# A change to a kernel

A Trainium2 kernel in Tile. Each change is traced through the code before it is run; then its result is given, and at the end why.

## The inputs

From the reference program:

~~~python
kernel_name = 'mk_conv_attn_hybrid_d4_conv_nchw256_880e36'
~~~

The reference program's inputs, by name, type and shape:

~~~text
x: float32 [2, 256, 48, 48]
L0_conv_ln_g: float32 [256]
L0_conv_ln_b: float32 [256]
L0_conv_pos_scale: float32 [1]
L0_conv_in_proj_w: float32 [1024, 256]
L0_conv_out_proj_w: float32 [256, 512]
L0_conv_conv_w_f: float32 [512, 4]
L0_conv_conv_b_f: float32 [512]
L0_conv_xproj_w_f: float32 [48, 512]
L0_conv_dtproj_w_f: float32 [512, 16]
L0_conv_dtproj_b_f: float32 [512]
L0_conv_A_log_f: float32 [512, 16]
L0_conv_D_f: float32 [512]
L0_conv_conv_w_b: float32 [512, 4]
L0_conv_conv_b_b: float32 [512]
L0_conv_xproj_w_b: float32 [48, 512]
L0_conv_dtproj_w_b: float32 [512, 16]
L0_conv_dtproj_b_b: float32 [512]
L0_conv_A_log_b: float32 [512, 16]
L0_conv_D_b: float32 [512]
L1_conv_Wqkv: float32 [256, 768]
L1_conv_bqkv: float32 [768]
L1_conv_dw_w: float32 [256, 1, 3, 3]
L1_conv_dw_b: float32 [256]
L1_conv_Wproj: float32 [256, 256]
L1_conv_bproj: float32 [256]
L1_conv_bn1_g: float32 [256]
L1_conv_bn1_b: float32 [256]
L1_conv_bn1_m: float32 [256]
L1_conv_bn1_v: float32 [256]
L1_conv_alpha1: float32 [1]
L1_conv_Wfc1: float32 [256, 2048]
L1_conv_bfc1: float32 [2048]
L1_conv_Wfc2: float32 [2048, 256]
L1_conv_bfc2: float32 [256]
L1_conv_bn2_g: float32 [256]
L1_conv_bn2_b: float32 [256]
L1_conv_bn2_m: float32 [256]
L1_conv_bn2_v: float32 [256]
L1_conv_alpha2: float32 [1]
L2_attn_W_embed: float32 [3, 768, 256]
L2_attn_b_embed: float32 [3, 768]
L2_attn_W_out: float32 [256, 768]
L2_attn_b_out: float32 [256]
L2_ffn_W_gat: float32 [256, 16]
L2_ffn_att_src: float32 [4, 4]
L2_ffn_att_dst: float32 [4, 4]
L2_ffn_b_gat: float32 [16]
L2_ffn_ln_gamma: float32 [16]
L2_ffn_ln_beta: float32 [16]
L2_ffn_W1: float32 [4, 256, 512]
L2_ffn_b1: float32 [4, 512]
L2_ffn_W2: float32 [4, 512, 256]
L2_ffn_b2: float32 [4, 256]
L2_ffn_edge_index: int32 [2, 1048576]
L3_attn_q_weight: float32 [256, 256]
L3_ffn_gate_w: float32 [256, 8]
L3_ffn_gate_b: float32 [8]
L3_ffn_w1: float32 [8, 256, 1024]
L3_ffn_b1: float32 [8, 1024]
L3_ffn_w2: float32 [8, 1024, 256]
L3_ffn_b2: float32 [8, 256]
~~~

## The kernel

This version passes the check below. Parts that the changes do not touch are left out, as marked.

~~~python
from contextlib import ExitStack
from itertools import chain, islice
import numpy as np
import concourse.bass as bass
import concourse.tile as tile
from concourse import bass_isa, mybir
from concourse._compat import with_exitstack
from concourse.masks import make_identity
F32 = mybir.dt.float32
I32 = mybir.dt.int32
BF16 = mybir.dt.bfloat16
AF = mybir.ActivationFunctionType
ALU = mybir.AluOpType
AX = mybir.AxisListType
PSUM = bass.MemoryType.PSUM
DRAM = bass.MemoryType.DRAM
P = 128
NB, C, HH, WW = 2, 256, 48, 48
L = HH * WW
T = NB * L
NT = T // P
W = 384
NCH = L // W
# ... lines 24 to 37 left out
class Env:
    def __init__(self, ctx, tc, p):
        nc = self.nc = tc.nc
        self.tc, self.p, self.n_pools = tc, p, 0
        const = ctx.enter_context(tc.tile_pool(name="const", bufs=1))
        self.const = const
        self.dram = ctx.enter_context(tc.tile_pool(name="dram", bufs=1, space=DRAM))
        self.vec = const.tile([P, _NV], F32, name="vec")
        nc.sync.dma_start(self.vec, p["vecs"])
        self.ident = const.tile([P, P], F32, name="ident")
# ... lines 48 to 55 left out
        self.xres = const.tile([P, 2, T], F32, name="xres")
        self.gmat = const.tile([P, P], F32, name="gmat")
        with tc.tile_pool(name="envw", bufs=1) as wp:
# ... lines 59 to 69 left out
def bc(ap, shape, axis):
    return ap.unsqueeze(axis).to_broadcast(shape)
def layernorm(E, wp, ps, src, dst, eps):
    nc = E.nc
    w = src.shape[2]
    half = wp.tile([P, w], F32, tag="ln_half", name="ln_half")
    nc.vector.tensor_tensor(half, src[:, 0, :], src[:, 1, :], ALU.add)
    yield
    mp = ps.tile([P, w], F32, tag="ln", name="ln_mean")
# ... lines 79 to 82 left out
    half = wp.tile([P, w], F32, tag="ln_half", name="ln_half")
    nc.vector.tensor_tensor(half, sq[:, 0, :], sq[:, 1, :], ALU.add)
    yield
    vp = ps.tile([P, w], F32, tag="ln", name="ln_var")
    nc.tensor.matmul(vp, lhsT=E.mean_c, rhs=half, start=True, stop=True)
    rs = wp.tile([P, w], F32, tag="ln_rs", name="ln_rs")
    nc.scalar.activation(rs, vp, AF.Sqrt, bias=E.eps[eps])
# ... lines 90 to 92 left out
def run(steps):
    for _ in steps:
        pass
def group_stats(E, wp, bank, b):
    nc = E.nc
    xb = E.xres[:, :, b * L : (b + 1) * L]
    gm, gr = E.gn[:, b, 0], E.gn[:, b, 1]
    mv = wp.tile([P, 2, 2], F32, tag="mv", name="mv")
    for k in range(2):
        st = wp.tile([P, NCH, 6], F32, tag="st", name="st")
        for c in range(NCH):
            nc.vector.bn_stats(st[:, c, :], xb[:, k, c * W : (c + 1) * W])
            yield
# ... lines 106 to 109 left out
    yield
    dv = wp.tile([P, 2], F32, tag="dv", name="dv")
    nc.vector.tensor_tensor(dv, mv[:, :, 0], gm, ALU.subtract)
# ... lines 113 to 117 left out
    yield
    nc.vector.reciprocal(gr, gr)
    yield
def load_x(E, b, c):
    xin = E.p["x"].rearrange("b (k p) n -> p b k n", p=P)
    E.nc.sync.dma_start(
        E.xres[:, :, b * L + c * W : b * L + (c + 1) * W], xin[:, b, :, c * W : (c + 1) * W]
    )
@with_exitstack
def layer0(ctx, E):
# ... lines 128 to 141 stand in the diff
    nc.sync.dma_start(w_in, p["in_proj_wT"].rearrange("(k p) m -> p k m", p=P))
    xi_d, z_d, yf_d = [], [], []
    edge = up.tile([P, DB, 3], F32, name="edge")
    nc.vector.memset(edge, 0.0)
    for b in range(NB):
        xi_d.append(E.dram.tile([P, DB, L + 6], F32, name=f"xi_d{b}"))
# ... lines 148 to 155 stand in the diff
        nc.sync.dma_start(pos, p["pos"].rearrange("(k p) n -> p k n", p=P)[:, :, c * W : (c + 1) * W])
        h = up.tile([P, 2, W], F32, tag="h", name="h")
        mp = hold()
        for k in range(2):
            nc.tensor.matmul(mp, lhsT=E.mean_c, rhs=src[:, k, :], start=k == 0, stop=k == 1)
        nc.vector.tensor_tensor(h, src, bc(mp, [P, 2, W], 1), ALU.subtract)
        sq = up.tile([P, 2, W], F32, tag="sq", name="sq")
        nc.scalar.activation(sq, h, AF.Square)
        yield
        vp = hold()
        for k in range(2):
            nc.tensor.matmul(vp, lhsT=E.mean_c, rhs=sq[:, k, :], start=k == 0, stop=k == 1)
        rs = up.tile([P, 2 * C], F32, tag="rs", name="rs")[:, :W]
        nc.scalar.activation(rs, vp, AF.Sqrt, bias=E.eps[1e-5])
        for k in range(2):
            nc.scalar.activation(
# ... lines 172 to 187 stand in the diff
                nc.tensor.matmul(
                    px, lhsT=w_in[:, k, m * P : (m + 1) * P], rhs=h[:, k, :],
                    start=k == 0, stop=k == 1,
                )
            xz = wp.tile([P, W], F32, tag="xz", name="xz")
            nc.scalar.copy(xz, px)
            if m < DB:
                nc.sync.dma_start(xi_d[b][:, m, 3 + c * W : 3 + (c + 1) * W], xz)
            else:
                nc.sync.dma_start(z_d[b][:, c, m - DB], xz)
            yield
    scanning = False
    first = project_in(0, 0)
    next(first)
    for b in range(NB):
        for c in range(NCH):
# ... lines 204 to 207 left out
    w_x, w_dt, nega, w_d = {}, {}, {}, {}
    for s in "fb":
        w_x[s] = big.tile([P, DB, 48], F32, name=f"w_x{s}")
        nc.sync.dma_start(w_x[s], p[f"xproj_wT_{s}"].rearrange("(k p) m -> p k m", p=P))
        w_dt[s] = big.tile([16, 512], F32, name=f"w_dt{s}")
# ... lines 213 to 219 stand in the diff
    w_out = big.tile([P, DB, C], F32, name="w_out")
    nc.sync.dma_start(w_out, p["out_proj_wT"].rearrange("(k p) m -> p k m", p=P))
    one = big.tile([P, 1], F32, name="one")
    nc.vector.memset(one, 1.0)
    state = big.tile([P, DB, NS], F32, name="state")
    w_cv = {}
    def taps(s):
        t = up.tile([P, DB * 4, P], F32, tag="w_cv", name="w_cv")
        for j in range(DB * 4):
            nc.scalar.activation(t[:, j, :], E.ident, AF.Copy, scale=E.v(f"conv_w_{s}", j, 1))
        return t
    def prepare(b, s, c, got):
        fwd = s == "f"
        t0 = c * W
        xw = up.tile([P, DB, W + 3], F32, tag="xw", name="xw")
        nc.sync.dma_start(xw, xi_d[b][:, :, t0 + (0 if fwd else 3) : t0 + W + (3 if fwd else 6)])
        if (b, s) not in w_cv:
            w_cv[b, s] = taps(s)
        yield
        xs = wp.tile([P, DB, W], F32, tag="xs", name="xs")
        for d in range(DB):
            px = hold()
            for k in range(4):
                o = k if fwd else 3 - k
# ... lines 244 to 247 left out
            nc.scalar.activation(xs[:, d, :], px, AF.Identity, bias=E.v(f"conv_b_{s}", d, 1))
            if d == 0:
                y = wp.tile([P, DB, W], F32, tag="y", name="y")
                if not fwd:
                    nc.sync.dma_start(y, z_d[b][:, c])
            yield
        nc.scalar.activation(xs, xs, AF.Silu)
        if not fwd:
            nc.scalar.activation(y, y, AF.Silu)
        yield
        pj = hold()
        for d in range(DB):
            nc.tensor.matmul(
                pj[:48, :], lhsT=w_x[s][:, d, :], rhs=xs[:, d, :], start=d == 0, stop=d == DB - 1
            )
        pr = wp.tile([48, W], F32, tag="pr", name="pr")
        nc.scalar.copy(pr, pj[:48, :])
# ... lines 265 to 271 stand in the diff
            nc.tensor.matmul(
                pd, lhsT=w_dt[s][:, d * P : (d + 1) * P], rhs=pr[0:16, :], start=True, stop=True
            )
            nc.scalar.activation(ex[:, d, :], pd, AF.Abs, bias=E.v(f"dt_b_{s}", d, 1))
            nc.scalar.activation(dt[:, d, :], pd, AF.Relu, bias=E.v(f"dt_b_{s}", d, 1))
            yield
        nc.scalar.activation(ex, ex, AF.Exp, scale=-1.0)
        dtu = wp.tile([P, DB, W], F32, tag="dtu", name="dtu")
        ln = up.tile([P, DB, W], F32, tag="ln", name="ln")
        nc.scalar.activation(dtu, ex, AF.Identity, bias=one)
        yield
# ... lines 283 to 302 stand in the diff
            for d in range(DB):
                nc.tensor.matmul(
                    po, lhsT=w_out[:, d, m * P : (m + 1) * P], rhs=y[:, d, :],
                    start=d == 0, stop=d == DB - 1,
                )
            xr = E.xres[:, m, b * L + c * W : b * L + (c + 1) * W]
            nc.vector.tensor_tensor(xr, xr, po, ALU.add)
            yield
    def head_products():
        DT, D = 6, 768
        for h, m, z in [(h, m, z) for h in range(3) for m in range(2) for z in range(2)]:
            w_eo = []
            for k in range(3):
                rows = slice((z * 3 + k) * P, (z * 3 + k + 1) * P)
                t = up.tile([P, 2, W], F32, tag=("pos", "h", "sq")[k], name="w_eo")
# ... lines 318 to 320 left out
                w_eo.append(t)
            yield
            pg = ps.tile([P, 2 * C], F32, tag="mm", name="pg")
# ... lines 324 to 327 left out
            if z == 0:
                part = up.tile([P, 2 * C], F32, tag="rs", name="part")
                nc.scalar.copy(part, pg)
# ... lines 331 to 333 left out
            yield
            pu = ps.tile([P, 2 * C], F32, tag="mm", name="pu")
# ... lines 336 to 344 left out
                nc.vector.tensor_copy(ub, pu[:, 0:2])
            else:
                nc.vector.tensor_tensor(ub, ub, pu[:, 0:2], ALU.add)
                nc.vector.tensor_tensor(ub[:, 1:2], ub[:, 1:2], E.v("b_out", m, 1), ALU.add)
# ... lines 349 to 355 stand in the diff
                held[n] = wp.tile([P, GN, W], F32, tag=n, name=n)
# ... lines 357 to 376 stand in the diff
                else:
                    nc.vector.tensor_tensor(y[:, d, :], yp[d], y[:, d, :], ALU.mult)
        at = 0
        for q, (d0, g, d) in enumerate(groups):
# ... lines 381 to 387 stand in the diff
                )
                if not fwd:
# ... lines 390 to 435 stand in the diff
            for _ in steps:
                pass
        return begun
    order = [
        (b, s, i, i if s == "f" else NCH - 1 - i) for b in range(NB) for s in "fb" for i in range(NCH)
    ]
    for steps in (first, project_in(0, 1)):
        for _ in steps:
            pass
# ... lines 445 to 451 stand in the diff
    heads = head_products()
    for i, (b, s, step, c) in enumerate(order):
        now, ready = ready, []
# ... lines 455 to 463 stand in the diff
            beside.append((group_stats(E, up, lambda: hold()[:, 0:2], 0), 15, 32))
        begun = scan(step, beside, begun, ready, *now)
        after = project_out(b, c, now[4]) if s == "b" else None
    for _ in after:
        pass
def same_block(E, wp, out, bits, value):
    nc = E.nc
    row = wp.tile([P, P], I32, tag="sb_row", name="sb_row")
    nc.gpsimd.iota(row, pattern=[[0, P]], base=0, channel_multiplier=1)
    nc.vector.tensor_single_scalar(row, row, bits, ALU.logical_shift_right)
    col = wp.tile([P, P], I32, tag="sb_col", name="sb_col")
    nc.gpsimd.iota(col, pattern=[[1, P]], base=0, channel_multiplier=0)
    nc.vector.tensor_single_scalar(col, col, bits, ALU.logical_shift_right)
    nc.vector.tensor_tensor(out, row, col, ALU.is_equal)
    nc.vector.tensor_scalar(out, out, value, None, ALU.mult)
def normalize_piece(E, wp, ps, c, eps=1e-5):
    cs = slice(c * W, (c + 1) * W)
    yield from layernorm(E, wp, ps, E.xres[:, :, cs], E.xn[:, :, cs], eps)
@with_exitstack
def layer1(ctx, E, edges):
    nc, tc, p = E.nc, E.tc, E.p
    HD, NTB = 32, L // P
    big = ctx.enter_context(tc.tile_pool(name="l1big", bufs=1))
    wp = ctx.enter_context(tc.tile_pool(name="l1w", bufs=2))
    gp = ctx.enter_context(tc.tile_pool(name="l1edge", bufs=1))
    lw = ctx.enter_context(tc.tile_pool(name="l1ln", bufs=1))
# ... lines 490 to 515 left out
    ps = ctx.enter_context(tc.tile_pool(name="l1ps", bufs=3, space=PSUM))
# ... lines 517 to 522 left out
            run(group_stats(E, wp, lambda: ps.tile([P, 2], F32, tag="mm", name="pg"), b))
# ... lines 524 to 530 left out
    for b in range(NB):
# ... lines 532 to 535 left out
            pk = ps.tile([P, 512], F32, tag="mm", name="pk")
# ... lines 537 to 555 left out
                pq = ps.tile([P, W], F32, tag="mm", name="pq")
# ... lines 557 to 563 left out
                pi = ps.tile([P, W], F32, tag="mm", name="pi")
# ... lines 565 to 589 left out
                pp = ps.tile([P, W], F32, tag="mm", name="pp")
# ... lines 591 to 603 left out
        def mlp(c, t1, midway, norm):
# ... lines 605 to 608 left out
                    pf = ps.tile([P, W], F32, tag="mm", name="pf")
# ... lines 610 to 617 left out
            ready = up(0)
            for g in range(16 // FG):
                hid = ready
                if g + 1 < 16 // FG:
                    ready = up(g + 1)
# ... lines 623 to 645 left out
        for c in range(NCH):
# ... lines 647 to 649 left out
            following = []
# ... lines 651 to 663 left out
def layer2_attn(ctx, E):
# ... lines 665 to 668 left out
    scale = C**-0.5
    big = ctx.enter_context(tc.tile_pool(name="l2big", bufs=1))
# ... lines 671 to 676 left out
    wp = ctx.enter_context(tc.tile_pool(name="l2w", bufs=2))
    ps = ctx.enter_context(tc.tile_pool(name="l2ps", bufs=3, space=PSUM))
    pss = ctx.enter_context(tc.tile_pool(name="l2pss", bufs=2, space=PSUM))
    psn = ctx.enter_context(tc.tile_pool(name="l2psn", bufs=1, space=PSUM))
    for b in range(NB):
# ... lines 682 to 685 left out
            tp = ps.tile([P, C], F32, tag="mm", name="tp")
# ... lines 687 to 689 left out
        for h in range(NH):
# ... lines 691 to 694 left out
                    pq = ps.tile([P, HW2], F32, tag="mm", name="pq")
# ... lines 696 to 724 left out
                    tp = ps.tile([P, 3, P], F32, tag="mm", name="tp")
# ... lines 726 to 737 left out
                    po = ps.tile([P, HW2], F32, tag="mm", name="po")
# ... lines 739 to 744 left out
            for m in range(2):
                for g in range(2):
                    o = t0 + h * S + g * HW2
                    py = ps.tile([P, HW2], F32, tag="mm", name="py")
# ... lines 749 to 757 left out
                    xr = E.xres[:, m, o : o + HW2]
                    nc.gpsimd.tensor_tensor(xr, xr, y, ALU.add)
LOW = -1e30
class Edges:
# ... lines 762 to 764 left out
    def __init__(self, ctx, E):
# ... lines 766 to 768 left out
        keep = ctx.enter_context(tc.tile_pool(name="gkept", bufs=1))
# ... lines 770 to 876 left out
def target_maxima(E, edges, t_src, taken, best):
    nc, tc = E.nc, E.tc
    H, F = 4, t_src.shape[1]
# ... lines 880 to 883 left out
        tc.tile_pool(name="gmax", bufs=1) as wp,
        tc.tile_pool(name="gmaxps", bufs=2, space=PSUM) as ps,
    ):
# ... lines 887 to 889 left out
        with tc.For_i(0, n_taken, 1):
# ... lines 891 to 895 left out
            for q in range(NT // QT):
# ... lines 897 to 899 left out
                with tc.For_i(0, EP, 1) as j:
# ... lines 901 to 908 left out
                    nc.gpsimd.indirect_dma_start(
                        out=gs, out_offset=None, in_=t_src[:, :],
                        in_offset=bass.IndirectOffsetOnAxis(ap=sidx, axis=0),
# ... lines 912 to 928 left out
def decode(nc, wp, bits, sidx, didx):
    nc.vector.tensor_scalar(sidx, bits, 13, 0x1FFF, ALU.logical_shift_right, ALU.bitwise_and)
    nc.vector.tensor_scalar(sidx, sidx, -1.0, float(T - 1), ALU.mult, ALU.add)
    none = wp.tile(list(bits.shape), F32, tag="none", name="none")
# ... lines 933 to 935 left out
def add_edges(E, pools, keys, t_src, t_dst, lo_row, hi_row, fp, beside=None):
    nc = E.nc
    H, X, F, HI = 4, 4, 20, NT
# ... lines 939 to 952 left out
    got = []
    for q in range(n // GQ):
        gs = cp.tile([P, GQ, F], F32, tag="gs", name="gs")
        gd = cp.tile([P, GQ, 2 * H], F32, tag="gd", name="gd")
        for j in range(GQ):
            o = q * GQ + j
            nc.gpsimd.indirect_dma_start(
                out=gs[:, j, :], out_offset=None, in_=t_src[:, :],
                in_offset=bass.IndirectOffsetOnAxis(ap=sidx[:, o : o + 1], axis=0),
            )
            nc.gpsimd.indirect_dma_start(
                out=gd[:, j, :], out_offset=None, in_=t_dst[:, :],
                in_offset=bass.IndirectOffsetOnAxis(ap=didx[:, o : o + 1], axis=0),
# ... lines 966 to 999 left out
def graph_scores(E, xn, g, edges, beside, n_beside):
    nc, tc, p = E.nc, E.tc, E.p
    H, X, F, HI = 4, 4, 20, NT
    DUMMY = T
    with ExitStack() as ctx:
        keep = ctx.enter_context(tc.tile_pool(name="gkeep", bufs=1))
# ... lines 1006 to 1011 left out
        with tc.tile_pool(name="gnode", bufs=1) as wp:
# ... lines 1013 to 1090 left out
            none = wp.tile([1, 2 * H], F32, name="none")
# ... lines 1092 to 1094 left out
        def behind_gathers():
            done = 0
# ... lines 1097 to 1142 left out
        with tc.tile_pool(name="gsc", bufs=1) as wp:
# ... lines 1144 to 1193 left out
def layer2_ffn(ctx, E, edges):
    nc, tc, p = E.nc, E.tc, E.p
    NX, FT = 4, 4
    AHEAD, BESIDE, EARLY = 2, 6, 8
    big = ctx.enter_context(tc.tile_pool(name="l2fbig", bufs=1))
    xn = E.xn
    w1 = big.tile([P, NX, 2, 512], F32, name="w1")
    w2 = big.tile([P, NX, FT, C], F32, name="w2")
# ... lines 1202 to 1204 left out
    b2 = big.tile([NX, C], F32, name="b2")
# ... lines 1206 to 1211 left out
    wp = ctx.enter_context(tc.tile_pool(name="l2fw", bufs=2))
    ps = ctx.enter_context(tc.tile_pool(name="l2fps", bufs=2, space=PSUM))
    pso = ctx.enter_context(tc.tile_pool(name="l2fpo", bufs=1, space=PSUM))
    with (
        tc.tile_pool(name="l2fln", bufs=2) as lw,
        tc.tile_pool(name="l2fpl", bufs=2, space=PSUM) as psl,
# ... lines 1218 to 1224 left out
            ph = ps.tile([P, W], F32, tag="mm", name="ph")
# ... lines 1226 to 1247 left out
    def pieces(a, b):
# ... lines 1249 to 1258 left out
    def weights(c):
        tp = psg.tile([NX, W], F32, tag="gp", name="tp")
        for j in range(W // P):
            nc.tensor.transpose(tp[:, j * P : (j + 1) * P], g[:, c * (W // P) + j, :], E.ident)
        gT = late.tile([NX, W], F32, tag="gT", name="gT")
        nc.vector.tensor_copy(gT, tp)
        return gT
# ... lines 1266 to 1269 left out
    def join(c):
        gT = weights(c)
        xr = E.xres[:, :, c * W : (c + 1) * W]
# ... lines 1273 to 1277 left out
    def later(c, norms):
        gT = weights(c)
        po = [pso.tile([P, W], F32, tag=f"po{m}", name=f"po{m}") for m in range(2)]
        for m in range(2):
            nc.tensor.matmul(
                po[m], lhsT=b2[:, m * P : (m + 1) * P], rhs=gT, start=True, stop=False
            )
        for e in range(NX):
            gp = spread(gT, e)
            for hid in hidden(c, e):
                next(norms, None)
            nc.vector.tensor_tensor(hid, hid, bc(gp, [P, FT, W], 1), ALU.mult)
            for m in range(2):
                for f in range(FT):
                    nc.tensor.matmul(
                        po[m], lhsT=w2[:, e, f, m * P : (m + 1) * P], rhs=hid[:, f, :],
                        start=False, stop=e == NX - 1 and f == FT - 1,
                    )
        for m in range(2):
            xr = E.xres[:, m, c * W : (c + 1) * W]
            nc.vector.tensor_tensor(xr, xr, po[m], ALU.add)
    n_late = T // W - EARLY
    joined = 0
    for i in range(n_late):
        done = [EARLY + i - 1] if i else []
        while joined * n_late < EARLY * (i + 1):
            join(joined)
            done.append(joined)
            joined += 1
        norms = chain.from_iterable(normalize_piece(E, late, psn, c) for c in done)
        later(EARLY + i, norms)
        run(norms)
class Gate:
    NX, CAP, JT, TG = 8, 720, 6, 3
    def __init__(self, E, keep, wp):
        nc, p = E.nc, E.p
        self.JP = JP = self.CAP // self.JT
        self.NJ = NJ = self.NX * self.JT
# ... lines 1316 to 1322 stand in the diff
        nc.sync.dma_start(self.tg[:, :, P:], p["m_gate_w"].rearrange("(k p) e -> p k e", p=P))
        nc.vector.tensor_copy(self.tg[:, :, :P], bc(E.ident, [P, 2, P], 1))
        self.lg = wp.tile([P, NT, NX], F32, name="lg")
        self.gsum = wp.tile([P, NX], F32, name="gsum")
# ... lines 1327 to 1329 left out
        ids_i = wp.tile([P, P], I32, name="ids_i")
# ... lines 1331 to 1333 left out
        part_i = wp.tile([P, 1], I32, name="part_i")
# ... lines 1335 to 1341 left out
        tid_i = wp.tile([P, NT], I32, name="tid_i")
# ... lines 1343 to 1345 left out
        self.before = wp.tile([P, NX], F32, name="before")
        nc.vector.memset(self.before, 0.0)
        self.table = wp.tile([JP, 2, NJ], F32, name="table")
    def sums(self, E, ps):
        nc = E.nc
        nc.vector.tensor_tensor(self.both, self.tg[:, 0, P:], self.tg[:, 1, P:], ALU.add)
        gp = ps.tile([P, self.NX], F32, tag="ln", name="gp")
        nc.tensor.matmul(gp, lhsT=self.ones, rhs=self.both, start=True, stop=True)
        nc.vector.tensor_copy(self.gsum, gp)
    def take(self, E, c, lw, psl):
        nc = E.nc
        TG, NX = self.TG, self.NX
# ... lines 1358 to 1373 left out
        rs = lw.tile([P, TG], F32, tag="gate_rs", name="gate_rs")
# ... lines 1375 to 1391 left out
    def place(self, E, a, b, ps):
        nc = E.nc
        NX, CAP, JT, JP, NJ = self.NX, self.CAP, self.JT, self.JP, self.NJ
        ids, ones = self.ids, self.ones
        n = b - a
        bs = slice(a, b)
# ... lines 1398 to 1400 left out
            def tile(shape, dtype, name, tag=None, bufs=None):
                if shape[1] != n:
                    return self.wp.tile(shape, dtype, tag=tag, name=name, bufs=bufs)
                most = [shape[0], NT // NB] + list(shape[2:])
                return self.wp.tile(most, dtype, tag=tag, name=name)[:, :n]
# ... lines 1406 to 1420 left out
        idx = wp.tile([P, n], F32, tag="idx", name="idx")
# ... lines 1422 to 1437 left out
        nc.vector.tensor_tensor(run, run, tot, ALU.subtract)
        nc.vector.tensor_tensor(run, run, pp, ALU.add)
        nc.vector.tensor_tensor(run, run, oh, ALU.mult)
        pos = wp.tile([P, n], F32, tag="pos", name="pos")
        nc.vector.tensor_reduce(pos, run, AX.X, ALU.add)
        nc.vector.tensor_scalar(pos, pos, -1.0, None, ALU.add)
        hi = wp.tile([P, n], F32, tag="hi", name="hi")
        nc.vector.tensor_scalar(hi, pos, float(JP), None, ALU.is_ge)
        for k in range(2, JT):
            nc.vector.scalar_tensor_tensor(hi, pos, float(k * JP), hi, ALU.is_ge, ALU.add)
        lo = wp.tile([P, n], F32, tag="lo", name="lo")
        nc.vector.scalar_tensor_tensor(lo, hi, float(-JP), pos, ALU.mult, ALU.add)
        nc.vector.scalar_tensor_tensor(hi, idx, float(JT), hi, ALU.mult, ALU.add)
        over = wp.tile([P, n], F32, tag="over", name="over")
        nc.vector.tensor_scalar(over, pos, float(CAP), float(NX * CAP), ALU.is_ge, ALU.mult)
        nc.vector.tensor_tensor(hi, hi, over, ALU.add)
        rhs = wp.tile([P, n, 2, NJ], F32, tag="rhs", name="rhs")
        table = [P, n, NJ]
        nc.vector.tensor_tensor(
            rhs[:, :, 0, :], bc(ids[:, :NJ], table, 1), bc(hi, table, 2), ALU.is_equal
        )
        nc.vector.tensor_tensor(rhs[:, :, 1, :], rhs[:, :, 0, :], bc(share, table, 2), ALU.mult)
        nc.vector.tensor_tensor(
            rhs[:, :, 0, :], rhs[:, :, 0, :], bc(self.tid[:, bs], table, 2), ALU.mult
        )
        tb = ps.tile([JP, 2, NJ], F32, tag="ln", name="tb")
        for i in range(n):
            ol = wp.tile([P, JP], F32, tag="ol", name="ol", bufs=3)
            nc.vector.tensor_scalar(ol, ids[:, :JP], lo[:, i : i + 1], None, ALU.is_equal)
            nc.tensor.matmul(tb, lhsT=ol, rhs=rhs[:, i], start=i == 0, stop=i == n - 1)
        if a == 0:
            nc.vector.tensor_copy(self.table, tb)
        else:
            nc.vector.tensor_tensor(self.table, self.table, tb, ALU.add)
# ... lines 1472 to 1480 stand in the diff
    MT = L // P
    xn = E.xn
    with (
        tc.tile_pool(name="l3big", bufs=1) as big,
        tc.tile_pool(name="l3w", bufs=3) as wp,
        tc.tile_pool(name="l3tok", bufs=2) as tok,
        tc.tile_pool(name="l3lw", bufs=2) as lw,
        tc.tile_pool(name="l3ln1", bufs=1) as ln1,
        tc.tile_pool(name="l3ps", bufs=2, space=PSUM) as ps,
        tc.tile_pool(name="l3po", bufs=3, space=PSUM) as pso,
    ):
# ... lines 1492 to 1495 left out
        gate.sums(E, psl)
        behind = normalize_piece(E, ln1, psl, T // W - 1)
        for b in range(NB):
            t0 = b * L
            xtok = tok.tile([P, MT, C], F32, tag="xtok", name="xtok")
            for i in range(MT):
                tp = ps.tile([P, C], F32, tag="mm", name="tp")
                for k in range(2):
                    nc.tensor.transpose(
                        tp[:, k * P : (k + 1) * P], xn[:, k, t0 + i * P : t0 + (i + 1) * P], E.ident
                    )
                nc.vector.tensor_copy(xtok[:, i, :], tp)
            for c in range(NCH):
                for m in range(2):
                    pq = ps.tile([P, W], F32, tag="mm", name="pq")
# ... lines 1511 to 1515 left out
                    nc.scalar.copy(qT[:, m, c * W : (c + 1) * W], pq)
            for c in range(NCH):
                po = [pso.tile([P, W], F32, tag="po", name=f"po{m}") for m in range(2)]
                for i in range(MT):
                    sp = ps.tile([P, W], F32, tag="mm", name="sp")
# ... lines 1521 to 1525 left out
                    if i % 3 == 2:
                        next(behind, None)
                    at = wp.tile([P, W], F32, tag="at", name="at")
                    nc.scalar.activation(at, sp, AF.Sigmoid)
                    for m in range(2):
                        nc.tensor.matmul(
                            po[m], lhsT=xtok[:, i, m * P : (m + 1) * P], rhs=at,
                            start=i == 0, stop=i == MT - 1,
                        )
                for m in range(2):
                    xr = E.xres[:, m, t0 + c * W : t0 + (c + 1) * W]
                    nc.vector.tensor_tensor(xr, xr, po[m], ALU.add)
                run(behind)
                behind = gate.take(E, b * NCH + c, lw, psl)
                if c == NCH - 1 and b < NB - 1:
                    behind = chain(behind, gate.place(E, b * n, (b + 1) * n, psl))
                elif c == NCH - 2 and b == NB - 1:
                    behind = chain(behind, gate.place(E, b * n, NT - gate.TG, psl))
        run(behind)
@with_exitstack
def layer3(ctx, E):
    nc, tc, p = E.nc, E.tc, E.p
    NX, FT, CAP, JT = Gate.NX, 8, Gate.CAP, Gate.JT
    JP = CAP // JT
    HC = CAP // 2
# ... lines 1551 to 1563 stand in the diff
        w2 = wts.tile([P, FT, C], F32, tag="w2", name="w2")
        nc.sync.dma_start(w2, p["m_w2"][e].rearrange("(k p) m -> p k m", p=P))
        b2 = wts.tile([P, C], F32, tag="b2", name="b2")
        nc.sync.dma_start(b2, p["m_b2"][e].partition_broadcast(P))
        return w1, w2, b2
    ready = weights(0)
    with (
        tc.tile_pool(name="l3gate", bufs=1) as gp,
        tc.tile_pool(name="l3ln", bufs=1, space=PSUM) as psl,
    ):
# ... lines 1574 to 1588 stand in the diff
                nc.gpsimd.indirect_dma_start(
# ... lines 1590 to 1598 stand in the diff
                            tp[:, j * JP : (j + 1) * JP],
# ... lines 1600 to 1605 stand in the diff
                    gs = slice(g * HC, (g + 1) * HC)
                    ph = ps.tile([P, HC], F32, tag="ph", name="ph")
                    for k in range(2):
                        nc.tensor.matmul(
                            ph, lhsT=w1[:, k, f * P : (f + 1) * P], rhs=xT[:, k, gs],
                            start=k == 0, stop=k == 1,
                        )
# ... lines 1613 to 1618 stand in the diff
                for j in range(JG):
                    py = ps.tile([JP, C], F32, tag="py", name="py")
                    for f in range(FT):
                        o = (j0 + j) * JP
                        nc.tensor.matmul(
                            py, lhsT=hid[:, f, o : o + JP], rhs=w2[:, f, :],
                            start=f == 0, stop=f == FT - 1,
                        )
                    nc.vector.tensor_tensor(ye[:, j, :], py, b2[:JP, :], ALU.add)
                    o = e * JT + j0 + j
                    nc.vector.tensor_scalar(
                        ye[:, j, :], ye[:, j, :], share_s[:, o : o + 1], None, ALU.mult
                    )
                fin = wp.tile([JP, JG, C], F32, tag="fin", name="fin")
                nc.gpsimd.memset(fin, 0.0)
                is_num = wp.tile([JP, JG, C], I32, tag="is_num", name="is_num")
                nc.vector.tensor_tensor(is_num, ye, ye, ALU.is_equal)
                nc.vector.copy_predicated(fin, is_num, ye)
                for s, op in enumerate((ALU.is_gt, ALU.is_lt)):
                    inf = wp.tile([JP, JG, C], I32, tag="inf", name="inf")
# ... lines 1639 to 1663 stand in the diff
        for c in range(NCH):
            E.nc.sync.dma_start(
                out[:, b, :, c * W : (c + 1) * W],
                E.xres[:, :, b * L + c * W : b * L + (c + 1) * W],
            )
@with_exitstack
def hybrid_kernel(ctx: ExitStack, tc: tile.TileContext, p: dict):
    E = Env(ctx, tc, p)
    layer0(E)
    with tc.tile_pool(name="norm", bufs=1) as pool:
        E.xn = pool.tile([P, 2, T], F32, name="xn")
# ... lines 1675 to 1683 left out
def _pos_table():
# ... lines 1685 to 1688 left out
    return np.concatenate([np.sin(s), np.cos(s)], axis=0).astype(f)
# ... lines 1690 to 1742 left out
~~~

## The check

Each version is built for the chip and then run in the instruction-level simulator with its race detector on. The run must end, and the outputs must be finite and agree with the reference within bounds. A version can fail by a data race, a semaphore race, a deadlock, NaN or inf, wrong values, a read of memory that it has not written, or a refusal by the build. The simulator fills memory that was never written with NaN and refuses most reads of bytes that still belong to an earlier tile. Tile gives a tile its slot at its first write; tiles of one tag take their slots in the order in which the code first writes them, while other ready work may be reordered; a deadlock over slots is found when the kernel is built. The race detector takes semaphore waits and drains, with what follows from them, as order. Queue order serves between TensorE's matmuls and transposes, except in the row-tile case below; on another engine it does not order a compute instruction's write after an earlier compute instruction's read, whatever the distance. It also counts as data races, when nothing orders them, two engines on one PSUM bank and 32-partition quadrant, reads included; two matmuls from different row tiles of one tiling mode into one bank and quadrant; and two Pool instructions in which different Q7 cores both read or both write the same 16 partitions, the cores being counted from each operand's start partition. A wait on an engine's compute instruction covers its earlier compute instructions. Most reads of SBUF or PSUM bytes last written under another tensor's name are refused, padding included.

## Change 1, to the kernel above

~~~diff
--- before.py
+++ after.py
@@ -128,14 +128,14 @@
     nc, tc, p = E.nc, E.tc, E.p
     NS, DB = 16, 4
     GN = 4
-    GP = ((1, 3), (2,))
-    LAG = 4
+    LAG = 2
+    BIG = 1e20
     big = ctx.enter_context(tc.tile_pool(name="l0big", bufs=1))
     dr = ctx.enter_context(tc.tile_pool(name="l0d", bufs=2, space=DRAM))
     wp = ctx.enter_context(tc.tile_pool(name="l0w", bufs=2))
     up = ctx.enter_context(tc.tile_pool(name="l0u", bufs=1))
-    psh = ctx.enter_context(tc.tile_pool(name="l0ps_h", bufs=5, space=PSUM))
-    ps = ctx.enter_context(tc.tile_pool(name="l0ps_s", bufs=1, space=PSUM))
+    psh = ctx.enter_context(tc.tile_pool(name="l0ps_h", bufs=2, space=PSUM))
+    ps = ctx.enter_context(tc.tile_pool(name="l0ps_s", bufs=2, space=PSUM))
     psy = ctx.enter_context(tc.tile_pool(name="l0ps_y", bufs=1, space=PSUM))
     load_x(E, 0, 0)
     w_in = big.tile([P, 2, 1024], F32, name="w_in")
@@ -148,8 +148,9 @@
         z_d.append(E.dram.tile([P, NCH, DB, W], F32, name=f"z_d{b}"))
         yf_d.append(E.dram.tile([P, NCH, DB, W], F32, name=f"yf_d{b}"))
     def hold():
-        pool, tag = (ps, "mm") if scanning else (psh, "hs")
-        return pool.tile([P, 512], F32, tag=tag, name="mm")[:, :W]
+        if scanning:
+            return ps.tile([P, 512], F32, tag="mm", name="mm")[:, :W]
+        return psh.tile([P, 1024], F32, tag="hs", name="mm")[:, :W]
     def project_in(b, c):
         src = E.xres[:, :, b * L + c * W : b * L + (c + 1) * W]
         pos = up.tile([P, 2, W], F32, tag="pos", name="pos")
@@ -172,16 +173,14 @@
                 pos[:, k, :], pos[:, k, :], AF.Identity, bias=E.v("ln_b", k, 1), scale=E.v("pos_scale")
             )
         yield
+        nc.vector.reciprocal(rs, rs)
+        yield
+        nc.vector.tensor_tensor(h, h, bc(rs, [P, 2, W], 1), ALU.mult)
         for k in range(2):
-            half = rs[:, k * (W // 2) : (k + 1) * (W // 2)]
-            nc.vector.reciprocal(half, half)
-            yield
-        for k in range(2):
-            nc.vector.tensor_tensor(h[:, k, :], h[:, k, :], rs, ALU.mult)
             nc.vector.scalar_tensor_tensor(
                 h[:, k, :], h[:, k, :], E.v("ln_g", k, 1), pos[:, k, :], ALU.mult, ALU.add
             )
-            yield
+        yield
         for m in range(2 * DB):
             px = hold()
             for k in range(2):
@@ -213,7 +212,7 @@
         nc.sync.dma_start(w_dt[s], p[f"dtproj_wT_{s}"])
         nega[s] = big.tile([P, DB * NS], F32, name=f"nega{s}")
         nc.scalar.activation(nega[s], E.v(f"A_log_{s}"), AF.Exp)
-        nc.vector.tensor_scalar(nega[s], nega[s], -1.0, None, ALU.mult)
+        nc.vector.tensor_scalar(nega[s], nega[s], -1.0, -1e-30, ALU.mult, ALU.min)
         w_d[s] = big.tile([P, DB, P], F32, name=f"w_d{s}")
         for d in range(DB):
             nc.vector.tensor_scalar(w_d[s][:, d, :], E.ident, E.v(f"D_{s}", d, 1), None, ALU.mult)
@@ -265,7 +264,10 @@
         bcd = dr.tile([48, W], F32, tag="bcd", name="bcd")
         nc.sync.dma_start(bcd[16:48, :], pr[16:48, :])
         yield
-        dt = wp.tile([P, DB, W], F32, tag="dt", name="dt")
+        lead, body = (0, slice(1, W + 1)) if fwd else (W, slice(0, W))
+        dts = wp.tile([P, DB, W + 1], F32, tag="dt", name="dt")
+        nc.vector.memset(dts[:, :, lead : lead + 1], BIG)
+        dt = dts[:, :, body]
         ex = up.tile([P, DB, W], F32, tag="ex", name="ex")
         for d in range(DB):
             pd = hold()
@@ -283,20 +285,16 @@
         nc.scalar.activation(ln, dtu, AF.Ln)
         yield
         yield
-        for d in range(DB + 1):
-            if d:
-                nc.gpsimd.tensor_tensor(
-                    dtu[:, d - 1, :], dt[:, d - 1, :], xs[:, d - 1, :], ALU.mult
-                )
-            if d < DB:
-                nc.vector.scalar_tensor_tensor(
-                    ex[:, d, :], dtu[:, d, :], -1.0, ex[:, d, :], ALU.add, ALU.subtract
-                )
-                nc.vector.tensor_tensor(dt[:, d, :], dt[:, d, :], ln[:, d, :], ALU.add)
-                nc.vector.tensor_tensor(dt[:, d, :], dt[:, d, :], ex[:, d, :], ALU.subtract)
-            else:
-                got.extend((b, s, c, xs, y, dt, dtu, bcd))
+        nc.vector.scalar_tensor_tensor(ex, dtu, -1.0, ex, ALU.add, ALU.subtract)
+        yield
+        nc.vector.tensor_tensor(dt, dt, ln, ALU.add)
+        yield
+        nc.vector.tensor_tensor(dt, dt, ex, ALU.subtract)
+        yield
+        for d in range(DB):
+            nc.gpsimd.tensor_tensor(dtu[:, d, :], dt[:, d, :], xs[:, d, :], ALU.mult)
             yield
+        got.extend((b, s, c, xs, y, dts, dtu, bcd))
     def project_out(b, c, y):
         for m in range(2):
             po = hold()
@@ -349,7 +347,7 @@
             yield
     groups = [(d0, g, d) for d0 in range(0, DB, 2) for g in range(NS // GN) for d in (d0, d0 + 1)]
     held = {}
-    def begin_group(q, b, s, c, xs, y, dt, dtu, bcd):
+    def begin_group(q, first_piece, b, s, c, xs, y, dts, dtu, bcd):
         d0, g, d = groups[q]
         if d == d0:
             for n, o in (("bb", 16), ("cc", 32)):
@@ -357,20 +355,31 @@
                 nc.sync.dma_start(
                     held[n], bcd[o + g * GN : o + (g + 1) * GN, :].partition_broadcast(P)
                 )
-        db = wp.tile([P, GN, W], F32, tag="db", name="db")
-        nc.gpsimd.tensor_tensor(db, bc(dtu[:, d, :], [P, GN, W], 1), held["bb"], ALU.mult)
+        lead, body = (0, slice(1, W + 1)) if s == "f" else (W, slice(0, W))
+        db = wp.tile([P, GN, W + 1], F32, tag="db", name="db")
+        nc.gpsimd.tensor_tensor(
+            db[:, :, body], bc(dtu[:, d, :], [P, GN, W], 1), held["bb"], ALU.mult
+        )
+        if first_piece:
+            nc.gpsimd.memset(db[:, :, lead : lead + 1], 0.0)
+        else:
+            nc.scalar.copy(db[:, :, lead], state[:, d, g * GN : (g + 1) * GN])
         return db, held["cc"]
-    def scan(step, beside, begun, following, b, s, c, xs, y, dt, dtu, bcd):
+    def scan(step, beside, begun, following, b, s, c, xs, y, dts, dtu, bcd):
         fwd = s == "f"
+        last, body = (W, slice(1, W + 1)) if fwd else (0, slice(0, W))
         yp = [None] * DB
         if not fwd:
             yf = up.tile([P, DB, W], F32, tag="ln", name="yf")
             nc.sync.dma_start(yf, yf_d[b][:, c])
         slot, done = 0, [0] * len(beside)
         waiting, summed = [], [0] * DB
-        def add_state(d, hc):
-            summed[d] += 1
-            nc.tensor.matmul(yp[d], lhsT=E.ident, rhs=hc, start=False, stop=summed[d] == NS)
+        def add_pair(d, hc):
+            for i in range(2):
+                summed[d] += 1
+                nc.tensor.matmul(
+                    yp[d], lhsT=E.ident, rhs=hc[:, i, :], start=False, stop=summed[d] == NS
+                )
             if summed[d] == NS:
                 if fwd:
                     nc.scalar.copy(y[:, d, :], yp[d])
@@ -381,7 +390,7 @@
             db, cc = begun
             if g == 0:
                 while waiting and waiting[0][1] < d0:
-                    add_state(*waiting.pop(0)[1:])
+                    add_pair(*waiting.pop(0)[1:])
                 yp[d] = psy.tile([P, W], F32, tag=f"y{d % 2}", name=f"yp{d}")
                 nc.tensor.matmul(
                     yp[d], lhsT=w_d[s][:, d, :], rhs=xs[:, d, :], start=True, stop=False
@@ -390,46 +399,47 @@
                     nc.tensor.matmul(
                         yp[d], lhsT=E.ident, rhs=yf[:, d, :], start=False, stop=False
                     )
-            for j in range(GN):
+            for j in range(0, GN, 2):
                 n = g * GN + j
-                on_pool = j in GP[(g + d) % 2]
-                hs = psh.tile([P, 512], F32, tag="hs", name="hs")[:, :W]
-                nc.scalar.activation(
-                    hs, dt[:, d, :], AF.Exp, scale=nega[s][:, d * NS + n : d * NS + n + 1]
-                )
-                to = wp.tile([P, W], F32, tag="ho", name="ho", bufs=4) if on_pool else hs
-                init = 0.0 if step == 0 else state[:, d, n : n + 1]
-                if fwd:
-                    nc.vector.tensor_tensor_scan(to, hs, db[:, j], init, ALU.mult, ALU.add)
-                    last = to[:, W - 1 : W]
-                else:
-                    nc.vector.tensor_tensor_scan(
-                        to[:, ::-1], hs[:, ::-1], db[:, j, ::-1], init, ALU.mult, ALU.add
+                on_pool = at * 3 % 8 >= 5
+                hs = psh.tile([P, 1024], F32, tag="hs", name="hs")[:, 511 - W : 513 + W]
+                for i in range(2):
+                    o = d * NS + n + i
+                    nc.scalar.activation(
+                        hs[:, i * (W + 1) : (i + 1) * (W + 1)], dts[:, d, :], AF.Exp,
+                        scale=nega[s][:, o : o + 1],
                     )
-                    last = to[:, 0:1]
-                hc = wp.tile([P, W], F32, tag="hcp" if on_pool else "hc", name="hc", bufs=4)
-                (nc.gpsimd if on_pool else nc.vector).tensor_tensor(hc, to, cc[:, j, :], ALU.mult)
+                to = wp.tile([P, 2 * (W + 1)], F32, tag="ho", name="ho") if on_pool else hs
+                way = slice(None) if fwd else slice(None, None, -1)
+                nc.vector.tensor_tensor_scan(
+                    to[:, way], hs[:, way],
+                    db[:, j : j + 2, :].rearrange("p i w -> p (i w)")[:, way], 0.0, ALU.mult, ALU.add,
+                )
+                to = to.rearrange("p (i w) -> p i w", i=2)
+                hc = wp.tile([P, 2, W], F32, tag="hcp" if on_pool else "hc", name="hc")
+                (nc.gpsimd if on_pool else nc.vector).tensor_tensor(
+                    hc, to[:, :, body], cc[:, j : j + 2, :], ALU.mult
+                )
                 if step < NCH - 1:
-                    nc.scalar.copy(state[:, d, n : n + 1], last)
+                    nc.scalar.copy(state[:, d, n : n + 2], to[:, :, last])
                 while waiting and waiting[0][0] + LAG <= at:
-                    add_state(*waiting.pop(0)[1:])
+                    add_pair(*waiting.pop(0)[1:])
                 if on_pool:
                     waiting.append((at, d, hc))
                 else:
-                    add_state(d, hc)
+                    add_pair(d, hc)
                 at += 1
-                if j % 2:
-                    slot += 1
-                    for i, (steps, n_steps, end) in enumerate(beside):
-                        while done[i] * end < n_steps * slot and next(steps, beside) is not beside:
-                            done[i] += 1
-                if j == 1:
+                slot += 1
+                for i, (steps, n_steps, end) in enumerate(beside):
+                    while done[i] * end < n_steps * slot and next(steps, beside) is not beside:
+                        done[i] += 1
+                if j == 0:
                     if q + 1 < len(groups):
-                        begun = begin_group(q + 1, b, s, c, xs, y, dt, dtu, bcd)
+                        begun = begin_group(q + 1, step == 0, b, s, c, xs, y, dts, dtu, bcd)
                     elif following:
-                        begun = begin_group(0, *following)
+                        begun = begin_group(0, step == NCH - 1, *following)
         for _, d, hc in waiting:
-            add_state(d, hc)
+            add_pair(d, hc)
         if fwd:
             nc.sync.dma_start(yf_d[b][:, c], y)
         for steps, _, _ in beside:
@@ -445,7 +455,7 @@
     ready = []
     for _ in prepare(0, "f", 0, ready):
         pass
-    begun = begin_group(0, *ready)
+    begun = begin_group(0, True, *ready)
     scanning = True
     pieces = [(0, c) for c in range(2, NCH)] + [(1, c) for c in range(NCH)]
     after = None
@@ -455,9 +465,9 @@
         beside = [(after, 2, 5)] if after else []
         if i + 1 < len(order):
             nb, s2, _, c2 = order[i + 1]
-            beside.append((prepare(nb, s2, c2, ready), 19, 29))
+            beside.append((prepare(nb, s2, c2, ready), 21, 29))
         if i < len(pieces):
-            beside.append((project_in(*pieces[i]), 14, 32))
+            beside.append((project_in(*pieces[i]), 12, 32))
         elif i < len(pieces) + 12:
             beside.append((islice(heads, 3), 3, 32))
         if (b, s, step) == (1, "f", 1):
@@ -1316,7 +1326,7 @@
         NX = self.NX
         self.wp = wp
         self.xt_d = E.dram.tile([T, C], F32, name="xt_d")
-        self.get = keep.tile([P, NT], I32, name="get")
+        self.out_row = keep.tile([JP, NJ], I32, name="out_row")
         self.token = keep.tile([JP, NJ], I32, name="token")
         self.share_s = keep.tile([JP, NJ], F32, name="share_s")
         self.tg = wp.tile([P, 2, P + NX], F32, name="tg")
@@ -1472,9 +1482,11 @@
         if b == NT:
             nc.vector.tensor_scalar(self.token, self.table[:, 0, :], -1.0, 0.0, ALU.add, ALU.max)
             nc.vector.tensor_copy(self.share_s, self.table[:, 1, :])
-        nc.vector.scalar_tensor_tensor(pos, idx, float(CAP), pos, ALU.mult, ALU.add)
-        nc.vector.tensor_tensor(pos, pos, over, ALU.add)
-        nc.vector.tensor_scalar(self.get[:, bs], pos, float(NX * CAP), None, ALU.min)
+            none = self.wp.tile([JP, NJ], F32, tag="none", name="none")
+            nc.vector.tensor_scalar(none, self.table[:, 0, :], 0.0, float(T + 1), ALU.is_equal, ALU.mult)
+            nc.vector.scalar_tensor_tensor(
+                self.out_row, self.table[:, 0, :], -1.0, none, ALU.add, ALU.add
+            )
         yield
 def layer3_attn(E, gate, psl):
     nc, tc, p = E.nc, E.tc, E.p
@@ -1551,13 +1563,14 @@
     FMAX = 3.4028234663852886e38
     keep = ctx.enter_context(tc.tile_pool(name="l3keep", bufs=1))
     wts = ctx.enter_context(tc.tile_pool(name="l3wt", bufs=2))
-    ybuf = E.dram.tile([NX * CAP + 1, C], F32, name="ybuf")
+    y_tok = E.dram.tile([T + 1, C], F32, name="y_tok")
     limit = keep.tile([P, 2, C], F32, name="limit")
     nc.vector.memset(limit[:, 0, :], 1e4)
     nc.vector.memset(limit[:, 1, :], -1e4)
-    zero = keep.tile([1, C], F32, name="zero")
-    nc.vector.memset(zero, 0.0)
-    nc.sync.dma_start(ybuf[NX * CAP : NX * CAP + 1, :], zero)
+    zero = keep.tile([P, C], F32, name="zero")
+    nc.gpsimd.memset(zero, 0.0)
+    for i in range(NT):
+        nc.sync.dma_start(y_tok[i * P : (i + 1) * P, :], zero)
     def weights(e):
         w1 = wts.tile([P, 2, FT * P], F32, tag="w1", name="w1")
         nc.sync.dma_start(w1, p["m_w1"][e].rearrange("(k p) m -> p k m", p=P))
@@ -1574,15 +1587,12 @@
         gate = Gate(E, keep, gp)
         layer3_attn(E, gate, psl)
         run(gate.place(E, NT - gate.TG, NT, psl))
-    token, share_s, get = gate.token, gate.share_s, gate.get
+    token, share_s, out_row = gate.token, gate.share_s, gate.out_row
     with (
         tc.tile_pool(name="l3x", bufs=2) as wp,
         tc.tile_pool(name="l3xps", bufs=2, space=PSUM) as ps,
     ):
-        for e in range(NX):
-            w1, w2, b2 = ready
-            if e + 1 < NX:
-                ready = weights(e + 1)
+        def fetch(e):
             xe = wp.tile([JP, JT, C], F32, tag="xe", name="xe")
             for j in range(JT):
                 o = e * JT + j
@@ -1590,9 +1600,11 @@
                     out=xe[:, j, :], out_offset=None, in_=gate.xt_d[:, :],
                     in_offset=bass.IndirectOffsetOnAxis(ap=token[:, o : o + 1], axis=0),
                 )
+            return xe
+        def turn(xe):
             xT = wp.tile([P, 2, CAP], F32, tag="xT", name="xT")
-            for k in range(2):
-                for g in range(2):
+            for g in range(2):
+                for k in range(2):
                     tp = ps.tile([P, HC], F32, tag="tp", name="tp")
                     for j in range(JT // 2):
                         nc.tensor.transpose(
@@ -1600,6 +1612,13 @@
                             xe[:, g * (JT // 2) + j, k * P : (k + 1) * P], E.ident[:JP, :JP],
                         )
                     nc.vector.tensor_copy(xT[:, k, g * HC : (g + 1) * HC], tp)
+            return xT
+        xT = turn(fetch(0))
+        xe = fetch(1)
+        for e in range(NX):
+            w1, w2, b2 = ready
+            if e + 1 < NX:
+                ready = weights(e + 1)
             hid = wp.tile([P, FT, CAP], F32, tag="hid", name="hid")
             for f in range(FT):
                 for g in range(2):
@@ -1613,6 +1632,10 @@
                     nc.scalar.activation(
                         hid[:, f, gs], ph, AF.Relu, bias=E.v("m_b1", e * FT + f, 1)
                     )
+            if e + 1 < NX:
+                xT = turn(xe)
+            if e + 2 < NX:
+                xe = fetch(e + 2)
             JG = 2
             for j0 in range(0, JT, JG):
                 ye = wp.tile([JP, JG, C], F32, tag="ye", name="ye")
@@ -1639,25 +1662,30 @@
                     nc.vector.tensor_scalar(inf, ye, -FMAX if s else FMAX, None, op)
                     for j in range(JG):
                         nc.vector.copy_predicated(fin[:, j, :], inf[:, j, :], limit[:JP, s, :])
-                o = e * CAP + j0 * JP
-                nc.sync.dma_start(
-                    ybuf[o : o + JG * JP, :].rearrange("(j p) d -> p j d", p=JP), fin
-                )
+                for j in range(JG):
+                    o = e * JT + j0 + j
+                    nc.gpsimd.indirect_dma_start(
+                        out=y_tok[:, :], in_=fin[:, j, :], in_offset=None,
+                        out_offset=bass.IndirectOffsetOnAxis(ap=out_row[:, o : o + 1], axis=0),
+                    )
+    TG = gate.TG
     with (
-        tc.tile_pool(name="l3y", bufs=6) as wp,
-        tc.tile_pool(name="l3yps", bufs=4, space=PSUM) as ps,
+        tc.tile_pool(name="l3y", bufs=4) as wp,
+        tc.tile_pool(name="l3yps", bufs=3, space=PSUM) as ps,
     ):
-        for i in range(NT):
-            yt = wp.tile([P, C], F32, tag="yt", name="yt")
-            nc.gpsimd.indirect_dma_start(
-                out=yt, out_offset=None, in_=ybuf[:, :],
-                in_offset=bass.IndirectOffsetOnAxis(ap=get[:, i : i + 1], axis=0),
+        for c in range(NT // TG):
+            yt = wp.tile([P, TG, C], F32, tag="yt", name="yt")
+            nc.sync.dma_start(
+                yt, y_tok[c * W : (c + 1) * W, :].rearrange("(i p) d -> p i d", p=P)
             )
-            yp = ps.tile([P, 2, P], F32, tag="yp", name="yp")
             for k in range(2):
-                nc.tensor.transpose(yp[:, k, :], yt[:, k * P : (k + 1) * P], E.ident)
-            xr = E.xres[:, :, i * P : (i + 1) * P]
-            nc.vector.tensor_tensor(xr, xr, yp, ALU.add)
+                yp = ps.tile([P, W], F32, tag="yp", name="yp")
+                for i in range(TG):
+                    nc.tensor.transpose(
+                        yp[:, i * P : (i + 1) * P], yt[:, i, k * P : (k + 1) * P], E.ident
+                    )
+                xr = E.xres[:, k, c * W : (c + 1) * W]
+                nc.vector.tensor_tensor(xr, xr, yp, ALU.add)
 def store_out(E):
     out = E.p["out"].rearrange("b (k p) n -> p b k n", p=P)
     for b in range(NB):
~~~

### Trace

1. Hunks in order.
   - Layer 0 pools: `psh` drops to 2 slots of [P,1024]; `ps` rises to 2.
   - `hold` follows the new shapes. `project_in` merges the reciprocal and the multiply.
   - `nega` gets a `min`.
   - `prepare` pads `dt` to W+1 with a `BIG` column. Its tail becomes whole-tile ops.
   - `begin_group` pads `db` with a lead column. `scan` takes two states per scan instruction and `add_pair` sums them.
   - The step counts become 21 and 12.
   - `Gate`: `get` becomes `out_row`.
   - Layer 3: `ybuf` becomes the zeroed `y_tok`, filled by scatter. `fetch`/`turn` run ahead, and the final read goes in pieces of 384 tokens.

2. PSUM of layer 0. `hs` is 4096 B, or 2 banks, times 2 slots: 4. `mm` takes 2, and `y0`, `y1` take 1 each: 8 of 8. Every matmul output from `hold` is `[:, :W]`, 1536 B from the start of the tile, so within one bank.

3. The window `511 - W : 513 + W` is 127:897, 770 columns = 2·385. Activation i=0 writes 127..511 (bank 0) and i=1 writes 512..896 (bank 1), so the seam falls on the bank boundary. The scan reads all 770, all written. The scan crosses two banks; the Trainium skill says that trn2 can read multiple banks with one instruction, and limits VectorE to one PSUM tensor input. Here `db` is in SBUF, so only `hs` counts. The multiply has `to` in PSUM and `cc` in SBUF, which is also legal; on the pool path `to` is a `wp` tile, so GpSimd never sees PSUM.

4. Does the seam restart the recurrence? Forward, columns 0 and 385 hold exp(1e20·nega). With nega near -1 that is 0, so the value there is 0·previous + `db` lead, which is the stored state. Backward, the flat reversal starts at i=1, w=384, the lead of i=1, runs to w=0, then meets i=0, w=384. `last` is W forward and 0 backward; `body` excludes the lead. All agree. The clamp -1e-30 would give exp(-1e-10) = 1, but it acts only for A_log below about -69; the values of A_log are not printed. 1e20·nega stays finite unless nega is enormous.

5. Who writes the lead columns? `dts` lead: `vector.memset`; body: the Relu for each d, then the adds. `db` lead: `gpsimd.memset` if `first_piece`, else `scalar.copy` from `state[:, d, g*GN:(g+1)*GN]`. At q=0, j=0 the call for q=1 reads group (d=1, g=0) before this scan overwrites it at q=1. At q=15, j=0 the call for the next piece reads (0,0), written at q=0. `step == NCH - 1` marks a following step 0. All 770 columns per pair have a writer.

6. Does `following` hold anything at q=15? Yields of `prepare`: 1 + 4 + 1 + 1 + 4 + 1 + 2 + 3 + 4 = 21, with `got.extend` after the last, so a 22nd call is needed. At slot 28, done reaches 21, and at slot 29 it stays there (21·29 is not below 21·29). At slot 30, 609 < 630 calls again and the list is filled. At q=15, j=0, slot is 31. `begin_group(0, ...)` therefore gets its eight values; their order matches both signatures. `project_in` yields 1+1+1+1+8 = 12, as declared.

7. The changed pacing moves `ln`, which shares the single-slot tag `ln` with `yf`. The Ln activation runs on call 13, when 12·29 = 348 < n·slot. Before, n=19 gave slot 19, at q=9 after its `yf` matmul. Now n=21 gives slot 17 (357), at q=8, j=0, while `yf[:, 3, :]` is still to be read at q=9. Is that a cycle? The `ln` write waits for `yf` to be released, so for the q=9 matmul. That matmul needs `yp[3]`, hence `yp[1]` evacuated, hence the pairs of d=1, flushed at q=8 by `waiting[0][1] < d0`. Those need `hs`, `db`, `cc` and `hc` tiles, and none reads `ln`. What follows `ln` before q=9 and depends on it belongs to `prepare` only. The other ready work may pass it, so this delays but makes no cycle.

8. Slots of the pool path. `at * 3 % 8 >= 5` holds at 2, 5, 7, 10, ...; `hcp` has two slots. The tile of 2 is consumed at 4, of 5 at 7, of 7 at 9. At 7 the live ones are 5 and 7. The tile of 10 comes after 7's consumption at 9. `hc`, `ho` and `db` have two slots and are used in order: `db` for q+1 is written in q, when q-1 is finished. `held` sets turn over at q=1, 3, ..., with the set before last already read.

9. `summed` gains 2 per pair: 8 pairs per d give 16 = `NS`, so the stop flag and the evacuation come once. The state copy on ScalarE and the multiply on VectorE both read the `hs` banks; Tile serializes two engines on a bank within a tensor, so no bank conflict.

10. SBUF of layer 0. `dt`: 6144 to 6160 B, two slots; `db` the same; `ho`: 4·1536 to 2·3080; `hc`/`hcp`: 4·1536 to 2·3072, equal. Growth is under 200 B with padding. The total cannot be formed from the printed lines.

11. `out_row`: an empty slot has table 0, giving -1 + (T+1) = T, the extra row; a filled slot gives `table - 1`, the same expression as `token`. Rows are at most T in a `[T + 1, C]` tile. Overflowing tokens get `hi` beyond `NJ`, so they match nothing and keep their zero row, like the old row `NX * CAP`. It is written when `b == NT`, as the last call is. `none` comes from `gate.wp`, still open there.

12. Does the scatter repeat an index? Empty slots all name row T, and the Trainium skill warns that only one duplicate lands. Row T is never read: the reads cover c·384 up to 4608. Real rows are unique, since each token has one `idx`. Tile orders the 36 zero writes, the 48 scatters over `y_tok[:, :]` and the later reads as accesses of one DRAM tile. The index tile [120,1] matches `fin[:, j, :]` [120,256].

13. Layer 3 order. `xT` of e is read by all `hid` matmuls before `turn(xe)` makes e+1; `xe` has two slots and `fetch(e + 2)` follows the turn of e+1. PSUM there is `tp`, `ph`, `py`, two each, 6 banks. e=6 turns 7 and skips the fetch; e=7 does neither.

14. Last loop: row c·384 + i·128 + p goes to column i·128 + p of `yp` after the transpose, matching `xres[:, k, c*W:]`. 12 pieces cover 4608. `yp` is 1536 B, one bank, three slots.

15. No fault was found. The riskiest access is `ln` taking `yf`'s slot earlier in the code; it closes because the q=9 `yf` matmul depends on nothing behind `ln`. Next is the lead column, closed by the `BIG` memset and the `db` lead writes. What remains is the unseen space total and the values of A_log. The forecast is a pass.

Verdict before the run: it passes the check (chance of passing: 77 in 100).

### Result

The version passed the check.

## Why change 1 passed

A near version produced NaN or inf:

~~~text
NonfiniteError: dt.float32@dt_356_set:[[1540, 128], [1, 385]]_scaled_and_biased has 128 nonfinite elements, 0.2597402597402597%
~~~

From that version to this one:

~~~diff
--- before.py
+++ after.py
@@ -130,5 +130,5 @@
     GN = 4
     LAG = 2
-    BIG = 1e33
+    BIG = 1e20
     big = ctx.enter_context(tc.tile_pool(name="l0big", bufs=1))
     dr = ctx.enter_context(tc.tile_pool(name="l0d", bufs=2, space=DRAM))
~~~

The easiest place to break was the padded lead column. Each `Exp` activation in `scan` takes all 385 columns of `dts[:, d, :]`, including the one set by `nc.vector.memset(dts[:, :, lead : lead + 1], BIG)`, and multiplies by `nega`. The product must drive the decay to 0, so that the scan restarts from the lead value of `db`, and must also stay finite.

The near version differs only in `BIG = 1e33`. Its message names the scaled and biased `dt` operand, 128 partitions by 385 columns, with 128 nonfinite elements: 128 of 49280 is 0.2597%, one per partition, so likely the lead column. With fp32's maximum of 3.4028e38, this needs |`nega`| above about 3.4e5 in those rows. `BIG = 1e20` leaves room up to about 3.4e18, while exp still reaches 0 for |`nega`| above roughly 1e-18. The pass shows that the inputs stay under the upper limit.

The deciding rule comes from the message: the scaled operand must be finite, whatever exp would return. The Trainium skill says that exp of -Inf is 0 on the chip, so the near version might reset correctly there; not run.

The trace in hindsight. Step 4 decided it: "1e20·nega stays finite unless nega is enormous", with the seam and direction checked correctly. Its "With nega near -1" was only a guess: the near version's overflow needs |`nega`| above about 3.4e5. Step 15 placed the `ln` slot first and the `BIG` column next, while the near run broke on that column.

Step 1 says "Its tail becomes whole-tile ops"; only the three Vector operations do, and the Pool multiplies stay under `for d in range(DB)`, four of them.

The counts of yields in step 6 hold, and so do the counts of steps 7 and 8. Steps 4 and 10 left the A_log values and the space total open; the pass settles both for this check. Step 7's freedom of other work to pass `ln` leaned on the scheduler, and the build found no deadlock.

To carry over. When a large sentinel is put into a tile that an activation multiplies by a data-dependent scale, check the product at both ends: large enough for exp to give 0, and finite before exp for the largest scale.
